# A change to a kernel

A Trainium2 kernel in raw Bass for eight cores. Each change is traced through the code before it is run; then its result is given, and at the end why.

## The inputs

From the reference program:

~~~python
kernel_name = 'mk_recurrent_d1_jaxref_1024_700f85'
~~~

The reference program's inputs, by name, type and shape, before any split over the cores:

~~~text
L0_attn_hidden_states: float32 [16, 2048, 1024]
L0_attn_Wq: float32 [1024, 1024]
L0_attn_Wk: float32 [1024, 1024]
L0_attn_Wv: float32 [1024, 1024]
L0_attn_Wc: float32 [1024, 1024]
L0_attn_terrace_mix: float32 [64]
L0_attn_index_decays: float32 [16, 64]
L0_attn_mega_decays: float32 [16]
L0_ffn_w_gate: int32 [3072, 1024]
L0_ffn_w_up: int32 [3072, 1024]
L0_ffn_w_down: int32 [1024, 3072]
~~~

## The kernel

This version passes the check below. Parts that the changes do not touch are left out, as marked.

~~~python
import numpy as np
import ml_dtypes
import concourse.bass as bass
import concourse.mybir as mybir
from concourse.bass_utils import run_bass_kernel_spmd
F32 = mybir.dt.float32
BF16 = mybir.dt.bfloat16
I32 = mybir.dt.int32
U8 = mybir.dt.uint8
AF = mybir.ActivationFunctionType
ALU = mybir.AluOpType
AXX = mybir.AxisListType.X
bf = ml_dtypes.bfloat16
NB, L, D, H, DH, SEG, R, NCH, FF = 2, 2048, 1024, 16, 64, 64, 32, 16, 3072
EPS_LN = 1e-5
EPS_W = 1e-5
NEG = -1e30
LN2 = 0.6931471805599453
C_TANH = 1.0 / 254.0
C_OUT = 0.5 / 127.0 ** 3
NHC = 24
PERM = [15 - j // 2 if j % 2 == 0 else j // 2 for j in range(16)]
POS = {c: j for j, c in enumerate(PERM)}
UNITS = [(0, 0, "W", 0, 0), (1, 1, "H", 15, 0), (2, 2, "H", 1, 0), (3, 0, "H", 15, 1), (4, 1, "H", 14, 0),
# ... lines 25 to 29 left out
UNIT_AT = {u[0]: u for u in UNITS}
PIECES = [u for u in UNITS if u[2] != "T"]
NPC = len(PIECES)
PIDX = {(k, c, a): x for x, (h, sl, k, c, a) in enumerate(PIECES)}
G_END = (PIDX[("H", 3, 0)] + 1, NPC)
CW = 576
def pcs_table():
    out = []
    for pos in range(16):
        c = PERM[pos]
        for part, k0, k1 in ((0, 0, min(8, c)), (1, 8, c)):
            for g in range(4):
                if k0 + g < k1:
                    out.append((pos, part, g, k0 // 4, (k1 - k0 - g + 3) // 4, k0 + g))
        if c > 0:
            out.append((pos, 2, (c - 1) % 4, (c - 1) // 4, 0, c - 1))
        out.append((pos, 3, c % 4, c // 4, 1, c))
    return out
PCS = pcs_table()
PCS_END = [max(x for x, u in enumerate(PCS) if u[2] == g) for g in range(4)]
E_OFF = {c: 64 * c * (c - 1) for c in range(16)}
E_LEN = 64 * 16 * 15
def piece_span(c, part):
    return (0, min(1024, 128 * c)) if part == 0 else (1024, 128 * c - 1024)
def vw_table():
    out = []
    for m in range(16):
        out.append((1, m, max(16, 2 * m + 1), 7 + m // 2, 9 + m // 2))
    for m in range(8):
        out.append((0, m, 0 if m == 0 else 2 * m + 1, 17 + m // 2, 23 + m // 4))
    return out
VW = vw_table()
NVW = len(VW)
NVB = 8
NWG = 4
SH = 12
HS_PCS = (31, 32, 34, 35)
HS_PCE, HS_W, HS_WE = 4, 5, 6
HS_KVE = (25, 17)
HS_Y = (28, 20)
HS_YE = (29, 21)
class Chain:
    def __init__(self, eng, sem):
        self.eng, self.sem, self.n = eng, sem, 0
        self.at = (sem, 0)
    def did(self, inst, sem=None, count=0):
        if sem is None:
            self.n += 1
            sem, count = self.sem, self.n
        inst.then_inc(sem, 1)
        self.at = (sem, count)
    def ready(self):
        self.after(self.at)
    def after(self, at):
        if at[1] > 0:
            self.eng.wait_ge(*at)
class K:
    def __init__(self):
        self.nc = nc = bass.Bass("TRN2", target_bir_lowering=False)
        self._declare_io()
        self._alloc_sbuf()
        self._alloc_psum()
        names = ["bar", "const", "su_a", "su_v", "su_p", "vself", "aself", "pself",
                 "wv", "wvr", "wst", "wc", "cl", "cs0", "cs1", "cs2", "cs3", "cd0", "cd1", "cd2", "cd3",
                 "st", "mv", "rs", "lnx", "lntr", "lncp", "xns",
                 "qk", "qe", "ke", "kt", "kte", "ve", "sq0", "sq1", "skt0", "skt1", "sv0", "sv1", "sv2",
                 "S", "mx", "ex", "df", "fx", "C", "rt", "ews", "ewt", "ewe", "pcs", "pce", "w", "we",
                 "vw", "kv", "kve", "y", "ye", "yo0", "yo1",
                 "ld0", "ld1", "lt0", "lt1", "lk0", "lk1",
# ... lines 99 to 101 left out
        self.sem = {n: nc.alloc_semaphore("s_" + n) for n in names}
    def _declare_io(self):
        nc = self.nc
        t = lambda n, s, d, k: nc.dram_tensor(n, s, d, kind=k).ap()
        ei = "ExternalInput"
        self.x = t("x", [NB, L, D], F32, ei)
        self.wqkT = t("wqkT", [8, 128, 2 * D], F32, ei)
        self.wvT = t("wvT", [128, 8 * D], F32, ei)
# ... lines 110 to 124 left out
        self.c_bd = t("c_bd", [128, 128], F32, ei)
        self.out = t("out", [NB, L, D], F32, "ExternalOutput")
        i = "Internal"
        self.scr_gu = t("scr_gu", [NHC, 128, 2048], BF16, i)
        self.scr_wd = t("scr_wd", [2, 128, NHC, 512], BF16, i)
        self.scr_qk = t("scr_qk", [8, 128, 2 * D], BF16, i)
        self.scr_v = t("scr_v", [128, 8 * D], BF16, i)
        self.xnD = t("xnD", [NB, 4, 128, 8 * 512], BF16, i)
        self.qD = t("qD", [NB, 8, 128, L], BF16, i)
        self.qtD = t("qtD", [NB, 8, 128, L], BF16, i)
        self.kD = t("kD", [NB, 8, 128, L], BF16, i)
        self.ktD = t("ktD", [NB, 8, 128, NCH * 128], BF16, i)
        self.vD = t("vD", [NB, 8, 128, NCH * 128], BF16, i)
        self.yD = t("yD", [NB, 8, 128, L], BF16, i)
        self.gD = t("gD", [NB, L, D], BF16, i)
    def _alloc_sbuf(self):
        nc = self.nc
        A = lambda n, s, d: nc.alloc_sbuf_tensor(n, s, d).ap()
# ... lines 143 to 163 left out
        SIZE = 201472
# ... lines 165 to 168 left out
        def carve(n, dt):
            o = self.at // width[dt]
            self.at += n * width[dt]
            assert self.at <= SIZE, (self.at, SIZE)
            return views[dt][:, o:o + n]
# ... lines 174 to 242 left out
    def _alloc_psum(self):
        nc = self.nc
        P = lambda n, s, d: nc.alloc_psum_tensor(n, s, d).ap()
        self.ps_s = P("ps_s", [128, 2048], F32)
        self.ps_xy = P("ps_xy", [128, 1024], F32)
        self.ps_pm = P("ps_pm", [128, 1024], F32)
        self.ps_x, self.ps_y = self.ps_xy[:, 0:512], self.ps_xy[:, 512:1024]
        self.ps_p, self.ps_m = self.ps_pm[:, 0:512], self.ps_pm[:, 512:1024]
        self.slot = [self.ps_s[:, 0:1024], self.ps_s[:, 1024:2048]]
        self.ps_mb = self.ps_m.bitcast(BF16)
        self.ps_pb = self.ps_p.bitcast(BF16)
        self.ring = (self.slot[0], self.slot[1], self.ps_p)
    def barrier(self, e, k):
        e.drain().then_inc(self.sem["bar"], 1)
        e.wait_ge(self.sem["bar"], 9 * (k // 2) + (5 if k % 2 == 0 else 9))
# ... lines 258 to 260 left out
            def _(t):
                self.pe_program(t)
            @blk.vector
            def _(v):
                self.dve_program(v)
            @blk.scalar
            def _(s):
                self.act_program(s)
            @blk.gpsimd
            def _(g):
                self.pool_program(g)
            @blk.sync
            def _(sy):
                self.sp_program(sy)
        return self.nc
    def wtile(self, kk):
        return (kk // 2) * 512 + (kk % 2) * 192
    def dup(self, t):
        return t.unsqueeze(2).broadcast_to([128, t.shape[1], 2])
    def pool_program(self, g):
# ... lines 281 to 291 left out
        g.dma_start(out=self.wv_sb, in_=self.wvT).then_inc(s["wv"], 16)
        for b in range(NB):
            if b > 0:
                self.pool_out(g, b - 1)
# ... lines 296 to 301 left out
            self.pool_main(g, b)
        self.pool_out(g, NB - 1)
    def pool_out(self, g, b):
        s = self.sem
        for lc in range(NCH):
            it = b * NCH + lc
            g.wait_ge(s["sx"], it + 1)
            g.wait_ge(s["fx%d" % (lc % 8)], 16 * (2 * b + lc // 8 + 1))
            g.tensor_tensor(out=self.xf[lc % 8], in0=self.tf[lc % 2], in1=self.xf[lc % 8],
                            op=ALU.add).then_inc(s["xo"], 1)
    def pool_gu(self, g, u):
        s = self.sem
        if u >= NWG:
            g.wait_ge(s["gu"], 2 * (u - NWG + 1))
            g.wait_ge(s["cs%d" % (u % NWG)], 16 * (u // NWG))
        g.dma_start(out=self.wgu[u % NWG], in_=self.wguT[u]).then_inc(s["lc%d" % (u % NWG)], 16)
    def pool_wd(self, g, dh):
        s = self.sem
        for q in range(4):
            if dh == 1:
                if q < 3:
                    g.wait_ge(s["wf"], q + 1)
                else:
                    g.wait_ge(s["dn"], 4)
                g.wait_ge(s["cd%d" % q], 16)
            g.dma_start(out=self.wd[:, 3072 * q:3072 * q + 3072].rearrange("p (u m) -> p u m", u=6),
                        in_=self.wdT[6 * q:6 * q + 6, :, 512 * dh:512 * dh + 512].rearrange("u p m -> p u m")
                        ).then_inc(s["pd%d" % q], 16)
    def pool_main(self, g, b):
        s = self.sem
        if b == 0:
            for u in range(NWG - 1):
                self.pool_gu(g, u)
            self.pool_wd(g, 0)
        for i in range(17):
            n = b * H + i
            for hs in range(32):
                kind, u, part = self.ffn_part(16 * i + hs // 2 - SH)
                if b == 0 and hs % 2 == 0:
                    if kind == "gu" and part == 1 and u + NWG - 1 < NHC:
                        self.pool_gu(g, u + NWG - 1)
                    if kind == "dn" and u == 3 and part == 1:
                        self.pool_wd(g, 1)
                if i < 16 and hs in (20, 22):
                    self.pool_ews(g, b, n, (hs - 20) // 2)
                if i > 0 and hs in (1, 3):
                    self.pool_ews(g, b, n - 1, 2 + hs // 2)
                if i == 16 and hs == 4:
                    g.wait_ge(s["pcs"], 4 * H * (b + 1))
                    g.dma_start(out=self.wc_sb.rearrange("p (c m) -> p c m", c=8),
                                in_=self.wcT).then_inc(s["wc"], 16)
                self.pool_ffn(g, b, i, hs)
    def ewt_at(self, n, q):
        return 768 * (q + 4 * (n % 2) if q < 2 else q)
    def pool_ews(self, g, b, n, q):
        s = self.sem
        gq = 4 * n + q
        g.wait_ge(s["rt"], 2 * n + q // 2 + 1)
        if gq - 2 >= 4 * b * H:
            g.wait_ge(s["ewt"], gq - 1)
        g.tensor_tensor(
            out=self.Ews[q % 2].rearrange("p (c m) -> p c m", c=4)[:, :, 64:256],
            in0=self.Ew[:, 1024 * q:1024 * q + 1024].rearrange("p (c m) -> p c m", c=4)[:, :, 64:256],
            in1=self.rt[q // 2][:, 4 * (q % 2):4 * (q % 2) + 4].unsqueeze(2).broadcast_to([128, 4, 192]),
            op=ALU.mult).then_inc(s["ews"], 1)
    def pool_ffn(self, g, b, i, hs):
        s = self.sem
        o = self.dn_done(i, hs)
        if o is None:
            return
        blk = o // 8
        O = 32 * b + o
        tc, dh = o % 4, (o % 8) // 4
        t0 = 512 * blk + 128 * tc
        g.wait_ge(s["g"], O + 1)
        g.dma_start(out=self.gD[b, t0:t0 + 128, 512 * dh:512 * dh + 512],
                    in_=self.g_st[o % 2]).then_inc(s["go%d" % (o % 2)], 16)
    def ffn_part(self, p):
        if p < 0 or p >= 256:
            return ("no", 0, 0)
        blk, G, q = p // 64, (p // 16 % 4) * 4 + p % 16 // 4, p % 4
        if G < 12:
            return ("gu", blk * NHC + 2 * G + q // 2, q % 2)
        return ("dn", blk * 8 + 2 * (G - 12) + q // 2, q % 2)
    def dn_done(self, i, hs):
        kind, u, part = self.ffn_part(i * 16 + hs // 2 - 1 - SH)
        return u if hs % 2 == 0 and kind == "dn" and part == 1 else None
    def sp_program(self, sy):
        s = self.sem
        for dst, src in ((self.id_sb, self.c_id), (self.tmr_sb, self.tm_row)):
            sy.dma_start(out=dst, in_=src).then_inc(s["const"], 16)
        for lc in range(6):
            self.sp_x(sy, 0, lc)
        for b in range(NB):
            if b == 0:
                self.sp_late(sy)
                self.sp_xn(sy, 0, 0)
            else:
                self.sp_out(sy, b - 1)
                sy.wait_ge(s["s"], NCH * b)
                sy.dma_start(out=self.wv_sb, in_=self.scr_v).then_inc(s["wvr"], 16)
                for p in range(4, 8):
                    self.sp_wqk(sy, p)
            for p in range(16):
                half, w = p // 8, 16 * b + p
                j = p % 2
                cols = slice(1024 * half, 1024 * half + 1024)
                sy.wait_ge(s["qe"], w + 1)
                sy.dma_start(out=self.qD[b, p % 8][:, cols], in_=self.q_st[j]).then_inc(s["sq%d" % j], 16)
                sy.dma_start(out=self.qtD[b, p % 8][:, cols], in_=self.qt_st[j]).then_inc(s["sq%d" % j], 16)
                sy.wait_ge(s["ke"], w + 1)
                sy.dma_start(out=self.kD[b, p % 8][:, cols], in_=self.k_st[j]).then_inc(s["sq%d" % j], 16)
                if p > 0:
                    self.sp_kt(sy, b, p - 1)
                if p in (1, 5, 9):
                    self.sp_xn(sy, b, (p + 3) // 4)
                if b == 0 and p >= 8:
                    sy.wait_ge(s["wp%d" % (p - 8)], 16)
                    sy.dma_start(out=self.scr_qk[p - 8], in_=self.wqk_sb[p - 8]).then_inc(s["wst"], 16)
# ... lines 421 to 446 left out
            self.barrier(sy, 2 * b + 1)
        self.sp_out(sy, NB - 1)
        for k in range(8):
            sy.wait_ge(s["fo%d" % k], 32 * NB)
    def sp_late(self, sy):
        s = self.sem
        for dst, src in ((self.half_sb, self.c_half), (self.hm_sb, self.c_hm), (self.hu_sb, self.c_hu),
                         (self.wm0_sb, self.c_wm0), (self.wm_sb, self.c_wm), (self.tw_col, self.tm_col),
                         (self.idc_sb, self.idec_c), (self.idr_sb, self.idec_r),
                         (self.mdr_sb, self.mdec_r), (self.pw_sb, self.c_pw), (self.bd_sb, self.c_bd)):
            sy.dma_start(out=dst, in_=src).then_inc(s["cl"], 16)
    def sp_wqk(self, sy, p):
        sy.dma_start(out=self.wqk_sb[p], in_=self.scr_qk[p]).then_inc(self.sem["wr%d" % p], 16)
    def sp_x(self, sy, b, lc):
        s = self.sem
        sy.dma_start(out=self.xin[lc % 6],
                     in_=self.x[b, lc * 128:lc * 128 + 128, :]).then_inc(s["x%d" % (lc % 6)], 16)
    def x_count(self, b, lc):
        return b * len(range(lc % 6, NCH, 6)) + lc // 6 + 1
    def sp_xf(self, sy, b, u):
        s = self.sem
        lc = self.out_chunk(u)
        if u >= 8:
            sy.wait_ge(s["fo%d" % (u % 8)], 16 * (2 * b + u // 8))
        sy.dma_start(out=self.xf[u % 8], in_=self.x[b, lc * 128:lc * 128 + 128, :]).then_inc(s["fx%d" % (u % 8)], 16)
    def sp_gf(self, sy, b, u):
        s = self.sem
        lc = self.out_chunk(u)
        if u >= 4:
            sy.wait_ge(s["sx"], b * NCH + u - 3)
        if u == 4:
            for j in range(2):
                sy.wait_ge(s["go%d" % j], 16 * 16 * (b + 1))
        sy.dma_start(out=self.gf[u % 4], in_=self.gD[b, lc * 128:lc * 128 + 128, :]).then_inc(s["fg%d" % (u % 4)], 16)
    def out_chunk(self, u):
        return (u + 8) % 16
    def sp_yf(self, sy, b, k):
        s = self.sem
        q = (k + 2) % 4
        if k >= 2:
            sy.wait_ge(s["s"], b * NCH + 4 * (k - 1))
        if k == 2:
            sy.wait_ge(s["yo0"], 32 * (b + 1) * H)
        sy.dma_start(out=self.yf[k % 2].rearrange("p (c m) -> p c m", c=8),
                     in_=self.yD[b].rearrange("c p m -> p c m")[:, :, 512 * q:512 * q + 512]
                     ).then_inc(s["fy%d" % (k % 2)], 16)
    def sp_out(self, sy, b):
        s = self.sem
        nxt = b + 1 if b + 1 < NB else None
        for u in range(4, 8):
            self.sp_xf(sy, b, u)
        for u in range(NCH):
# ... lines 499 to 501 left out
                self.sp_yf(sy, b, u // 4 + 1)
            if 8 <= u + 5 < NCH:
                self.sp_xf(sy, b, u + 5)
            if nxt is not None:
                if u >= 9 and u % 2 == 1:
                    self.sp_wqk(sy, u // 2 - 4)
                if u == 11:
                    self.sp_xn(sy, nxt, 0)
    def v_count(self, b, n, j):
        return b * len(range(j, NCH, 3)) + len(range(j, n, 3))
    def sp_xn(self, sy, b, q):
        s = self.sem
        sy.wait_ge(s["lncp"], b * NCH + 4 * q + 4)
        sy.dma_start(out=self.xnD[b, q].rearrange("p (c m) -> p c m", c=8),
                     in_=self.xn.rearrange("p (c m) -> p c m", c=8)[:, :, 512 * q:512 * q + 512]
                     ).then_inc(s["xns"], 16)
    def sp_kt(self, sy, b, p):
        s = self.sem
        sy.wait_ge(s["kte"], 16 * b + p + 1)
        cols = slice(1024 * (p // 8), 1024 * (p // 8) + 1024)
        sy.dma_start(out=self.ktD[b, p % 8][:, cols], in_=self.kt_st[p % 2]).then_inc(s["skt%d" % (p % 2)], 16)
    def sp_main(self, sy, b):
        s = self.sem
        self.sp_block(sy, b, 0)
        if b > 0:
            for u in range(NWG - 1):
                self.sp_gu(sy, b, u)
        for i in range(17):
            if i < 15:
                self.sp_heads(sy, b, i + 1)
            if i < 16:
                self.sp_qt(sy, b, i)
            for c in range(NCH):
                kind, u, part = self.ffn_part(16 * i + c - SH)
                if kind == "gu" and part == 0:
                    if u % NHC == 0 and u > 0:
                        self.sp_wd(sy, b, u // NHC, 0)
                    if u + NWG - 1 < 4 * NHC and not (b == 0 and u + NWG - 1 < NHC):
                        self.sp_gu(sy, b, u + NWG - 1)
                if b == 0:
                    self.sp_cast(sy, kind, u, part)
                if kind == "gu" and part == 1 and u % NHC == NHC - 1 and u // NHC < 3:
                    self.sp_block(sy, b, u // NHC + 1, after=u)
                if kind == "dn" and u % 8 == 3 and part == 1 and not (b == 0 and u < 8):
                    self.sp_wd(sy, b, u // 8, 1)
                if i == 16 and c == 2:
                    sy.wait_ge(s["S"], NPC * H * (b + 1))
                    for lc in range(4):
                        self.sp_xf(sy, b, lc)
                if i == 16 and c == 3 and b + 1 < NB:
                    sy.wait_ge(s["gu"], 2 * 4 * NHC * (b + 1))
                    for lc in range(6):
                        self.sp_x(sy, b + 1, lc)
                if i == 16 and c == 7:
                    sy.wait_ge(s["ewt"], 4 * H * (b + 1))
                    for j in range(2):
                        sy.wait_ge(s["go%d" % j], 16 * (16 * b + 12))
                    for u in range(4):
                        self.sp_gf(sy, b, u)
                if i == 16 and c == 11:
                    sy.wait_ge(s["yo1"], 32 * H * (b + 1))
                    for k in range(2):
                        self.sp_yf(sy, b, k)
    def sp_cast(self, sy, kind, u, part):
        s = self.sem
        if kind == "gu" and part == 1 and u < NHC:
            sy.wait_ge(s["lc%d" % (u % NWG)], 16 * (u // NWG + 1))
            sy.dma_start(out=self.scr_gu[u], in_=self.wgu[u % NWG]).then_inc(s["cs%d" % (u % NWG)], 16)
            if 4 <= u < 8:
                self.sp_wds(sy, u - 4, 0)
        if kind == "dn" and part == 0 and 4 <= u < 8:
            self.sp_wds(sy, u - 4, 1)
    def sp_wds(self, sy, q, dh):
        s = self.sem
        sy.wait_ge(s["pd%d" % q], 16 * (dh + 1))
        sy.dma_start(out=self.scr_wd[dh, :, 6 * q:6 * q + 6, :],
                     in_=self.wd[:, 3072 * q:3072 * q + 3072].rearrange("p (u m) -> p u m", u=6)
                     ).then_inc(s["cd%d" % q], 16)
    def sp_heads(self, sy, b, i):
        s = self.sem
        n = b * H + i
        j = i % 2
        if i >= 2:
            sy.wait_ge(s["S"], NPC * (n - 1))
        p, r0 = i // 2, 64 * (i % 2)
        for half in range(2):
            sy.dma_start(out=self.qd[j][64 * half:64 * half + 64, :],
                         in_=self.qD[b, p, r0:r0 + 64, :]).then_inc(s["ld%d" % j], 16)
            sy.dma_start(out=self.kd[j][64 * half:64 * half + 64, :],
                         in_=self.kD[b, p, r0:r0 + 64, :]).then_inc(s["ld%d" % j], 16)
    def sp_qt(self, sy, b, i):
        s = self.sem
        n = b * H + i
        j = i % 2
        p, r0 = i // 2, 64 * (i % 2)
        if i >= 2:
            sy.wait_ge(s["y"], 2 * (n - 1))
        for half in range(2):
            sy.dma_start(out=self.qtd[j][64 * half:64 * half + 64, :],
                         in_=self.qtD[b, p, r0:r0 + 64, :]).then_inc(s["lt%d" % j], 16)
        if i % 2 == 0:
            if i >= 4:
                sy.wait_ge(s["y"], 2 * (n - 2))
            sy.dma_start(out=self.kt[p % 2], in_=self.ktD[b, p]).then_inc(s["lk%d" % (p % 2)], 16)
            sy.dma_start(out=self.v[p % 2], in_=self.vD[b, p]).then_inc(s["lk%d" % (p % 2)], 16)
    def sp_gu(self, sy, b, u):
        s = self.sem
        U = 4 * NHC * b + u
        if U >= NWG:
            sy.wait_ge(s["gu"], 2 * (U - NWG + 1))
        if NHC <= U < NHC + NWG:
            sy.wait_ge(s["cs%d" % (U % NWG)], 16 * (NHC // NWG))
        sy.dma_start(out=self.wgu[U % NWG], in_=self.scr_gu[u % NHC]).then_inc(s["lw%d" % (U % NWG)], 16)
    def sp_block(self, sy, b, blk, after=None):
        s = self.sem
        if after is not None:
            sy.wait_ge(s["gu"], 2 * (4 * NHC * b + after + 1))
        sy.dma_start(out=self.xb, in_=self.xnD[b, blk]).then_inc(s["xb"], 16)
        if blk == 0 and b > 0:
            self.sp_wd(sy, b, 0, 0)
    def sp_wd(self, sy, b, blk, dh):
        s = self.sem
        B = 4 * b + blk
        for q in range(4):
            if dh == 0:
                if blk > 0 and q == 0:
                    sy.wait_ge(s["dn"], 8 * B)
            elif q < 3:
                sy.wait_ge(s["wf"], 3 * B + q + 1)
            else:
                sy.wait_ge(s["dn"], 8 * B + 4)
            if B == 1 and dh == 0:
                sy.wait_ge(s["cd%d" % q], 32)
            sy.dma_start(out=self.wd[:, 3072 * q:3072 * q + 3072].rearrange("p (u m) -> p u m", u=6),
                         in_=self.scr_wd[dh, :, 6 * q:6 * q + 6, :]).then_inc(s["wd%d" % q], 16)
    def act_program(self, a):
        s = self.sem
        ch = Chain(a, s["aself"])
        self.act_setup(a)
        for b in range(NB):
            if b == 0:
                for lc in range(8):
# ... lines 644 to 654 left out
        for u in range(NCH):
            self.act_ostore(a, NB - 1, u)
    def act_ostore(self, a, b, u):
        s = self.sem
        lc = self.out_chunk(u)
        a.wait_ge(s["xo"], b * NCH + u + 1)
        a.dma_start(out=self.out[b, lc * 128:lc * 128 + 128, :], in_=self.xf[u % 8]).then_inc(s["fo%d" % (u % 8)], 16)
# ... lines 662 to 681 left out
    def act_setup(self, a):
        s = self.sem
        a.wait_ge(s["const"], 16 * 2)
        a.activation(out=self.omt, in_=self.tmr_sb, func=AF.Sigmoid, scale=-1.0).then_inc(s["su_a"], 1)
    def act_decays(self, a):
        s = self.sem
        a.wait_ge(s["cl"], 16 * 11)
        a.activation(out=self.tw_col, in_=self.tw_col, func=AF.Sigmoid)
        a.activation(out=self.eid1, in_=self.idc_sb, func=AF.Exp)
        a.activation(out=self.idr_sb, in_=self.idr_sb, func=AF.Exp).then_inc(s["su_a"], 1)
        a.wait_ge(s["su_v"], 1)
        a.activation(out=self.mega, in_=self.lnm, func=AF.Exp).then_inc(s["su_a"], 1)
    def act_tpow(self, a, h):
        s = self.sem
        if h >= 2:
            a.wait_ge(s["su_v"], h)
        a.activation(out=self.tpow[h % 2], in_=self.pw_sb, func=AF.Exp,
                     scale=self.lnm[:, h:h + 1]).then_inc(s["su_a"], 1)
# ... lines 700 to 722 left out
    def act_kt(self, a, b, p):
        s = self.sem
        j, w = p % 2, 16 * b + p
        a.wait_ge(s["kt"], w + 1)
        if p >= 2:
            a.wait_ge(s["skt%d" % j], 16 * (w // 2))
        a.activation(out=self.kt_st[j], in_=self.ps_mb, func=AF.Copy).then_inc(s["kte"], 1)
    def unit(self, b, gi):
        return (self.slot[0], self.slot[1], self.ps_xy)[(gi + (0 if b == 0 else NCH)) % 3]
    def out_unit(self, lc):
        return (self.slot[0], self.slot[1], self.ps_xy)[lc % 3]
    def act_main(self, a, b):
        s = self.sem
        a.wait_ge(s["su_p"], 3 + b)
        for i in range(17):
            n = b * H + i
            for hs in range(32):
# ... lines 740 to 742 left out
                if i > 0:
                    self.act_second(a, n - 1, hs)
                    for jp in range(2):
                        if hs == HS_YE[jp] + 1:
                            self.act_ystore(a, b, n - 1, jp)
                if hs not in UNIT_AT:
                    continue
                h, sl, kind, c, part = UNIT_AT[hs]
# ... lines 751 to 774 left out
    def act_piece(self, a, n, c, part, sl):
        s = self.sem
        hp, j = n % 2, 16 * part + POS[c]
        m0, w = piece_span(c, part)
        e0 = E_OFF[c] + m0
        a.wait_ge(s["mx"], NPC * n + PIDX[("H", c, part)] + 1)
        a.activation(out=self.E[:, e0:e0 + w], in_=self.ring[sl][:, 0:w], func=AF.Exp,
                     bias=self.nm[hp][:, j:j + 1], accum_out=self.acc[hp][:, j:j + 1]).then_inc(s["ex"], 1)
    def act_factor(self, a, n, g):
        s = self.sem
        a.wait_ge(s["df"], 2 * n + g + 1)
        if n > 0:
            a.wait_ge(s["C"], 2 * (n - 1) + g + 1)
        a.activation(out=self.f[g], in_=self.diff[g], func=AF.Exp).then_inc(s["fx"], 1)
    def act_ewt(self, a, n, q):
        s = self.sem
        a.wait_ge(s["ewt"], 4 * n + q + 1)
        k = 2 * (n - 1) if q < 2 else 2 * n
        if k > 0:
            a.wait_ge(s["y"], k)
        o = self.ewt_at(n, q)
        a.activation(out=self.EwT[:, o:o + 768], in_=self.ps_pb[:, 0:768],
                     func=AF.Copy).then_inc(s["ewe"], 1)
# ... lines 798 to 802 left out
                a.wait_ge(s["w"], m)
            a.activation(out=self.pcs_sb, in_=self.ps_m, func=AF.Copy).then_inc(s["pce"], 1)
        if hs == HS_WE:
            a.wait_ge(s["w"], m + 1)
            if m > 0:
                a.wait_ge(s["vw"], NVW * m)
            a.activation(out=self.w2.rearrange("p (k t) -> p k t", t=2), in_=self.dup(self.ps_m),
                         func=AF.Copy).then_inc(s["we"], 1)
        for jp, end in ((1, 16), (0, 24)):
            if hs == HS_KVE[jp]:
                k = 2 * m + (1 if jp == 1 else 2)
                a.wait_ge(s["kv"], NVW * m + end)
                if m > 0:
                    a.wait_ge(s["y"], k - 2)
                a.activation(out=self.kv_sb[jp], in_=self.ps_m, func=AF.Copy).then_inc(s["kve"], 1)
        for jp in range(2):
            if hs == HS_YE[jp]:
                k = 2 * m + (1 if jp == 1 else 2)
                a.wait_ge(s["y"], k)
                if m > 0:
                    a.wait_ge(s["yo%d" % jp], 32 * m)
                a.activation(out=self.y_st[jp], in_=self.ps_m, func=AF.Copy).then_inc(s["ye"], 1)
    def act_ystore(self, a, b, m, jp):
        s = self.sem
        hh = m % H
        a.wait_ge(s["ye"], 2 * m + (1 if jp == 1 else 2))
        for half in range(2):
            t0 = 1024 * jp + 512 * half
            a.dma_start(out=self.yD[b, hh // 2, 64 * (hh % 2):64 * (hh % 2) + 64, t0:t0 + 512],
                        in_=self.y_st[jp][64 * half:64 * half + 64, :]).then_inc(s["yo%d" % jp], 16)
    def act_ffn(self, a, b, i, hs):
        s = self.sem
        if hs % 2 == 0:
            kind, u, part = self.ffn_part(16 * i + hs // 2 - SH)
            if kind == "gu" and part == 1:
                U = 4 * NHC * b + u
                a.wait_ge(s["gu"], 2 * U + 1)
                if U >= 2:
                    a.wait_ge(s["a"], 2 * (U - 2) + 1)
                a.activation(out=self.th[U % 2], in_=self.ps_x, func=AF.Tanh, scale=C_TANH).then_inc(s["th"], 1)
        o = self.dn_done(i, hs)
        if o is not None:
            O = 32 * b + o
            a.wait_ge(s["dn"], O + 1)
            if O > 0:
                a.wait_ge(s["g"], O)
            a.activation(out=self.t2, in_=(self.ps_x if o % 2 == 0 else self.ps_y), func=AF.Tanh,
                         scale=0.5 * C_OUT).then_inc(s["t2"], 1)
    def dve_program(self, v):
        ch = Chain(v, self.sem["vself"])
        for b in range(NB):
            if b == 0:
                for lc in range(4):
                    self.dve_stats(v, ch, b, lc)
                self.dve_rstd(v, ch, b, 0)
                for lc in range(4, 8):
                    self.dve_stats(v, ch, b, lc)
                    self.dve_xn(v, ch, b, lc - 4)
                self.dve_rstd(v, ch, b, 1)
                for lc in range(4, 8):
                    self.dve_xn(v, ch, b, lc)
                for lc in range(8, 12):
                    self.dve_stats(v, ch, b, lc)
                self.dve_rstd(v, ch, b, 2)
            else:
                for lc in range(2):
                    self.dve_stats(v, ch, b, lc)
# ... lines 870 to 885 left out
        for lc in range(NCH):
            self.dve_out(v, ch, NB - 1, lc)
    def dve_decays(self, v, ch):
        s = self.sem
        def op(inst):
            ch.did(inst)
            ch.ready()
# ... lines 893 to 912 left out
    def dve_T4(self, v, ch, h):
        s = self.sem
        v.wait_ge(s["su_a"], 4 + h)
        ch.did(v.tensor_tensor(out=self.tnrm.rearrange("p (j r) -> p j r", j=4),
                               in0=self.bd_sb.rearrange("p (j r) -> p j r", j=4),
                               in1=self.norm[:, 32 * h:32 * h + 32].unsqueeze(1).broadcast_to([128, 4, 32]),
                               op=ALU.mult))
        ch.ready()
        ch.did(v.tensor_tensor(out=self.T4[:, 128 * h:128 * h + 128], in0=self.tpow[h % 2], in1=self.tnrm,
                               op=ALU.mult), s["su_v"], 2 + h)
        ch.ready()
    def dve_stats(self, v, ch, b, lc):
        s = self.sem
        k, q = lc % 4, lc // 4
        mv = self.mv[q % 2]
        v.wait_ge(s["x%d" % (lc % 6)], 16 * self.x_count(b, lc))
        bn = self.bn[:, 12 * k:12 * k + 12]
        ch.ready()
        ch.did(v.bn_stats(out=bn[:, 0:6], in_=self.xin[lc % 6][:, 0:512]))
        ch.did(v.bn_stats(out=bn[:, 6:12], in_=self.xin[lc % 6][:, 512:1024]))
        ch.ready()
        ch.did(v.bn_aggr(out=mv[:, 2 * k:2 * k + 2], in_=bn))
# ... lines 935 to 948 left out
    def ln_bank(self, lc):
        return self.ps_mb if lc < 8 and lc % 2 == 1 else self.ps_pb
    def dve_xn(self, v, ch, b, lc):
        s = self.sem
        it = b * NCH + lc
        xnv = self.xn.rearrange("p (c m) -> p c m", c=8)
        v.wait_ge(s["lntr"], it + 1)
        if b > 0 and lc == 0:
            v.wait_ge(s["xns"], 64 * b)
        ch.did(v.tensor_copy(out=xnv[:, :, lc * 128:lc * 128 + 128],
                             in_=self.ln_bank(lc).rearrange("p (c m) -> p c m", c=8)), s["lncp"], it + 1)
# ... lines 960 to 1026 left out
    def dve_window(self, v, ch, n, q, sl):
        s = self.sem
        x = PIDX[("W", q, 0)]
        v.wait_ge(s["S"], NPC * n + x + 1)
        ps = self.ring[sl].rearrange("p (k m) -> p k m", k=2)[:, :, 0:384].rearrange("p k (j m) -> p k j m", j=2)
        ch.did(v.tensor_reduce(out=self.nm[n % 2][:, 32 + 4 * q:36 + 4 * q].rearrange("p (k j) -> p k j", k=2),
                               in_=ps, axis=AXX, op=ALU.max, negate=True), s["mx"], NPC * n + x + 1)
        self.at_max = ch.at
    def dve_piece(self, v, ch, n, c, part, sl):
        s = self.sem
        x = PIDX[("H", c, part)]
        j = 16 * part + POS[c]
        m0, w = piece_span(c, part)
        v.wait_ge(s["S"], NPC * n + x + 1)
        ch.did(v.tensor_reduce(out=self.nm[n % 2][:, j:j + 1], in_=self.ring[sl][:, 0:w], axis=AXX, op=ALU.max,
                               negate=True), s["mx"], NPC * n + x + 1)
        self.at_max = ch.at
    def group(self, t, g, k):
        return t.rearrange("p (t j) -> p t j", j=16)[:, 0:k, 8 * g:8 * g + 8]
    def dve_nmin(self, v, ch, n, g):
        ch.after(self.at_max)
        ch.did(v.tensor_reduce(out=self.nmin, in_=self.group(self.nm[n % 2], g, 3).rearrange("p t j -> p j t"),
                               axis=AXX, op=ALU.min))
        self.at_nmin = ch.at
    def dve_diff(self, v, ch, n, g):
        s = self.sem
        ch.after(self.at_nmin)
        if n > 0:
            v.wait_ge(s["fx"], 2 * (n - 1) + g + 1)
        ch.did(v.tensor_tensor(out=self.diff[g].rearrange("p (t j) -> p t j", t=3),
                               in0=self.nmin.unsqueeze(1).broadcast_to([128, 3, 8]),
                               in1=self.group(self.nm[n % 2], g, 3), op=ALU.subtract), s["df"], 2 * n + g + 1)
    def dve_facc(self, v, ch, n, g):
        s = self.sem
        v.wait_ge(s["fx"], 2 * n + g + 1)
        v.wait_ge(s["ex"], NPC * n + G_END[g])
        ch.did(v.tensor_tensor(out=self.facc.rearrange("p (t j) -> p t j", t=3),
                               in0=self.f[g].rearrange("p (t j) -> p t j", t=3),
                               in1=self.group(self.acc[n % 2], g, 3), op=ALU.mult))
        self.at_facc = ch.at
    def dve_Z(self, v, ch, n, g):
        ch.after(self.at_facc)
        ch.did(v.reduce_sum(out=self.acc[n % 2][:, 48 + 8 * g:56 + 8 * g],
                            in_=self.facc.rearrange("p (t j) -> p j t", t=3), axis=AXX))
        self.at_Z = ch.at
    def dve_rr(self, v, ch, n, g):
        ch.after(self.at_Z)
        ch.did(v.reciprocal(out=self.rr.rearrange("p (t j) -> p t j", t=2),
                            in_=self.acc[n % 2].rearrange("p (t j) -> p t j", t=4)[:, 2:4, 8 * g:8 * g + 8]))
        self.at_rr = ch.at
    def dve_rt(self, v, ch, n, g):
        s = self.sem
        ch.after(self.at_rr)
        if n > 0:
            v.wait_ge(s["ews"], 4 * (n - 1) + 2 * g + 2)
        ch.did(v.tensor_scalar_mul(out=self.rt[g], in0=self.rr[:, 0:8], scalar1=self.tw_col), s["rt"], 2 * n + g + 1)
    def dve_fr(self, v, ch, n, g):
        ch.after(self.at_rr)
        ch.did(v.tensor_tensor(out=self.fr.rearrange("p (t j) -> p t j", t=3),
                               in0=self.f[g].rearrange("p (t j) -> p t j", t=3),
                               in1=self.rr[:, 8:16].unsqueeze(1).broadcast_to([128, 3, 8]), op=ALU.mult))
        self.at_fr = ch.at
# ... lines 1089 to 1095 left out
        fr = self.fr.rearrange("p (t i u) -> p t i u", t=3, u=2)
        eid = self.eid2[:, 2 * h:2 * h + 2].unsqueeze(1).unsqueeze(1).broadcast_to([128, 3, 4, 2])
        for odd, k, o in ((0, 62, 30 + 248 * g), (1, 66, 32 + 264 * g)):
            inst = v.tensor_tensor(out=Cv[:, :, o:o + 4 * k].rearrange("p t (i k) -> p t i k", k=k)[:, :, :, 0:2],
                                   in0=fr[:, :, :, odd].unsqueeze(3).broadcast_to([128, 3, 4, 2]), in1=eid,
                                   op=ALU.mult)
            if odd == 0:
                ch.did(inst)
        ch.did(inst, s["C"], 2 * n + g + 1)
    def dve_vw(self, v, ch, m, hs):
        s = self.sem
        p = (m % H) // 2
        vo = 64 * (m % 2)
        for k, (jp, M, lo, at, on_pe) in enumerate(VW):
            if at != hs:
                continue
            n = NVW * m + k
            if k == 0:
                v.wait_ge(s["we"], m + 1)
                if m % 2 == 0:
                    v.wait_ge(s["lk%d" % (p % 2)], 32 * ((m // H) * 4 + p // 2 + 1))
            if n >= NVB:
                v.wait_ge(s["kv"], n - NVB + 1)
            nr = 16 * jp + 16 - lo
            w = self.w2.rearrange("p (k r t) -> p k r t", k=16, t=2)[:, M, lo:lo + nr, :]
            vv = self.v[p % 2][:, 128 * M + vo:128 * M + vo + 64].rearrange("p (e t) -> p e t", t=2)
            ch.did(v.tensor_tensor(out=self.vwb[n % NVB][:, (lo - 16 * jp) * 64:1024]
                                   .rearrange("p (r e t) -> p r e t", e=32, t=2),
                                   in0=w.unsqueeze(2).broadcast_to([128, nr, 32, 2]),
                                   in1=vv.unsqueeze(1).broadcast_to([128, nr, 32, 2]), op=ALU.mult),
                   s["vw"], n + 1)
    def dve_ffn(self, v, ch, b, i, hs):
        s = self.sem
        p = i * 16 + hs // 2 - SH
        if hs % 2 == 1:
            kind, u, part = self.ffn_part(p)
            if kind == "gu" and part == 1:
                U = 4 * NHC * b + u
                v.wait_ge(s["th"], U + 1)
                ch.ready()
                ch.did(v.scalar_tensor_tensor(out=self.ag, in0=self.th[U % 2], scalar=1.0, in1=self.ps_x,
                                              op0=ALU.add, op1=ALU.mult), s["a"], 2 * U + 1)
        if hs % 2 == 0:
            kind, u, part = self.ffn_part(p - 1)
            if kind == "gu" and part == 1:
                U = 4 * NHC * b + u
                v.wait_ge(s["gu"], 2 * U + 2)
                if u % NHC == 0 and U > 0:
                    v.wait_ge(s["dn"], 8 * (U // NHC))
                ch.ready()
                ch.did(v.tensor_tensor(out=self.h[:, 512 * (u % NHC):512 * (u % NHC) + 512], in0=self.ag,
                                       in1=self.ps_y, op=ALU.mult), s["a"], 2 * U + 2)
        o = self.dn_done(i, hs)
        if o is not None:
            O = 32 * b + o
            v.wait_ge(s["t2"], O + 1)
            if o >= 2 or b > 0:
                v.wait_ge(s["go%d" % (o % 2)], 16 * (O // 2))
            ch.did(v.scalar_tensor_tensor(out=self.g_st[o % 2], in0=self.t2, scalar=1.0,
                                          in1=(self.ps_x if o % 2 == 0 else self.ps_y), op0=ALU.add, op1=ALU.mult),
                   s["g"], O + 1)
    def dve_out(self, v, ch, b, lc):
        s = self.sem
        it = b * NCH + lc
        v.wait_ge(s["s"], it + 1)
        v.wait_ge(s["fg%d" % (lc % 4)], 16 * (4 * b + lc // 4 + 1))
        if lc >= 2:
            v.wait_ge(s["xo"], it - 1)
        ch.did(v.scalar_tensor_tensor(out=self.tf[lc % 2], in0=self.out_unit(lc), scalar=0.5 * C_OUT,
                                      in1=self.gf[lc % 4], op0=ALU.mult, op1=ALU.mult), s["sx"], it + 1)
    def pe_program(self, t):
        s = self.sem
        t.wait_ge(s["const"], 16 * 2)
        for b in range(NB):
            if b == 0:
                for lc in range(8):
# ... lines 1172 to 1182 left out
            self.barrier(t, 2 * b + 1)
        t.wait_ge(s["wc"], 16 * NB)
        for lc in range(NCH):
            self.pe_out(t, NB - 1, lc)
    def pe_ln(self, t, b, lc):
        s = self.sem
        it = b * NCH + lc
        t.wait_ge(s["lnx"], it + 1)
        k = it if lc >= 8 else it - 1
        if lc >= 2 and k > 0:
            t.wait_ge(s["lncp"], k)
        for dc in range(8):
            mm = t.matmul(self.ln_bank(lc)[:, dc * 128:dc * 128 + 128], self.xt[lc % 2][:, dc * 128:dc * 128 + 128],
                          self.id_sb, start=True, stop=True, is_transpose=True)
        mm.then_inc(s["lntr"], 1)
# ... lines 1198 to 1212 left out
    def unit_freed(self, t, b, gi):
        s = self.sem
        if gi < 0:
            if b > 0:
                t.wait_ge(s["sx"], b * NCH + gi + 1)
        elif gi >= 32:
            t.wait_ge(s["ve"], b * NCH + gi - 31)
        elif gi % 2 == 0:
            t.wait_ge(s["qe"], 16 * b + gi // 2 + 1)
        else:
            t.wait_ge(s["ke"], 16 * b + gi // 2 + 1)
# ... lines 1224 to 1260 left out
    def pe_kt(self, t, b, p):
        s = self.sem
        w = 16 * b + p
        t.wait_ge(s["ke"], w + 1)
        if p > 0:
            t.wait_ge(s["kte"], w)
        for c in range(8):
            mm = t.matmul(self.ps_mb[:, c * 128:c * 128 + 128],
                          self.k_st[p % 2][:, 128 * c:128 * c + 128], self.id_sb,
                          start=True, stop=True, is_transpose=True)
        mm.then_inc(s["kt"], 1)
# ... lines 1272 to 1300 left out
    def slot_free(self, t, n, hs):
# ... lines 1302 to 1304 left out
        before = [u for u in UNITS[:x] if u[1] == sl]
        nb = n
        if not before:
            before, nb = [u for u in UNITS if u[1] == sl], n - 1
        h, sl, kind, c, part = before[-1]
# ... lines 1310 to 1335 left out
    def pe_piece(self, t, n, c, part, sl):
# ... lines 1337 to 1341 left out
        for k in range((w + 511) // 512):
            rb = 64 * k
            e = min(512, w - 512 * k)
            mm = t.matmul(ps[:, 512 * k:512 * k + e], qd[rb:rb + 64, 128 * c:128 * c + 128],
                          kd[rb:rb + 64, m0 + 512 * k:m0 + 512 * k + e], start=True,
                          stop=not (masked and 512 * k + e == w))
        if masked:
            rb = 64 * ((w - 1) // 512)
            mm = t.matmul(ps[:, w - 64:w], self.hu_sb[rb:rb + 64, :], self.hm_sb[rb:rb + 64, :], start=False, stop=True)
        mm.then_inc(s["S"], 1)
    def pe_pcs(self, t, n, q):
        s = self.sem
        t.wait_ge(s["C"], 2 * n + q // 2 + 1)
        if q == 0:
            if n % H > 0:
                t.wait_ge(s["ye"], 2 * n)
            t.matmul(self.ps_m, self.zero_sb, self.T4[:, 0:512], start=True, stop=False)
        for x, (pos, part, g, o, nk, kb) in enumerate(PCS):
            if pos // 4 != q:
                continue
# ... lines 1362 to 1380 left out
        h, sl, kind, c, part = [u for u in UNITS[:x] if u[1] == 2][-1]
# ... lines 1382 to 1395 left out
    def pe_second(self, t, b, m, hs):
# ... lines 1397 to 1400 left out
        if hs == HS_W:
# ... lines 1402 to 1405 left out
            mm.then_inc(s["w"], 1)
        for k, (jp, M, lo, at, on_pe) in enumerate(VW):
            if on_pe != hs:
                continue
# ... lines 1410 to 1427 left out
                self.pe_y(t, b, m, jp)
    def pe_y(self, t, b, m, jp):
        s = self.sem
        h = m % H
        p = h // 2
        vo = 64 * (m % 2)
        v = self.v[p % 2]
        ew = self.EwT
        k = 2 * m + (1 if jp == 1 else 2)
        t.wait_ge(s["kve"], k)
        t.wait_ge(s["ewe"], 4 * m + 4)
        if jp == 1:
            t.wait_ge(s["lt%d" % (m % 2)], 32 * (8 * b + (m % H) // 2 + 1))
        for rr in range(8):
            for half in range(2):
                r = 16 * jp + 8 * half + rr
                rb = 64 * half
                t.matmul(self.ps_m[rb:rb + 64, 64 * rr:64 * rr + 64], self.kv_sb[jp][rb:rb + 64, 64 * rr:64 * rr + 64],
                         self.qtd[m % 2][rb:rb + 64, 64 * r:64 * r + 64], start=rr == 0, stop=False,
                         tile_position=(rb, rb))
        for kk in range(4):
            for half in range(2):
                c = 8 * jp + 4 * half + kk
                o = self.ewt_at(m, POS[c] // 4) + 192 * (POS[c] % 4)
                rb = 64 * half
                if c > 0:
                    t.matmul(self.ps_m[rb:rb + 64, 128 * kk:128 * kk + 64], v[:, 128 * (c - 1) + vo:128 * (c - 1) + vo + 64],
                             ew[:, o:o + 64], start=False, stop=False, tile_position=(0, rb))
                mm = t.matmul(self.ps_m[rb:rb + 64, 128 * kk:128 * kk + 128], v[:, 128 * c + vo:128 * c + vo + 64],
                              ew[:, o + 64:o + 192], start=False, stop=kk == 3, tile_position=(0, rb))
        mm.then_inc(s["y"], 1)
    def pe_ffn(self, t, b, i, hs):
        s = self.sem
        kind, u, part = self.ffn_part(16 * i + hs // 2 - SH)
        half = hs % 2
        if kind == "no":
            return
        if kind == "gu":
            U = 4 * NHC * b + u
            uu, blk = u % NHC, u // NHC
            if half == 0:
                if part == 0:
                    if U < NHC:
                        t.wait_ge(s["lc%d" % (U % NWG)], 16 * (U // NWG + 1))
                    else:
                        t.wait_ge(s["lw%d" % (U % NWG)], 16 * ((U - NHC) // NWG + 1))
                    if uu == 0:
                        t.wait_ge(s["xb"], 16 * (4 * b + blk + 1))
                if uu == 0 and U > 0:
                    t.wait_ge(s["g"], 8 * (4 * b + blk) - 1 + part)
                elif U > 0:
                    t.wait_ge(s["a"], 2 * U - 1 + part)
            ps = self.ps_x if part == 0 else self.ps_y
            for dc in range(4 * half, 4 * half + 4):
                mm = t.matmul(ps, self.wgu[U % NWG][:, 1024 * part + 128 * dc:1024 * part + 128 * dc + 128],
                              self.xb[:, 512 * dc:512 * dc + 512], start=dc == 0, stop=dc == 7)
            if half == 1:
                mm.then_inc(s["gu"], 1)
            return
        O = 32 * b + u
        o, blk = u % 8, u // 8
        tc, dh = o % 4, o // 4
        ps = self.ps_x if o % 2 == 0 else self.ps_y
        q = 2 * part + half
        if q == 0:
            if o < 2:
                t.wait_ge(s["a"], 2 * NHC * (4 * b + blk + 1))
            else:
                t.wait_ge(s["g"], O - 1)
        if tc == 0:
            if 4 * b + blk == 0:
                t.wait_ge(s["pd%d" % q], 16 * (dh + 1))
            else:
                t.wait_ge(s["wd%d" % q], 16 * (2 * (4 * b + blk - 1) + dh + 1))
        for hc in range(6 * q, 6 * q + 6):
            mm = t.matmul(ps, self.h[:, 512 * hc + 128 * tc:512 * hc + 128 * tc + 128],
                          self.wd[:, 512 * hc:512 * hc + 512], start=hc == 0, stop=hc == 23)
        if q == 3:
            mm.then_inc(s["dn"], 1)
        elif o == 3:
            mm.then_inc(s["wf"], 1)
# ... lines 1509 to 1526 left out
def _tiles(w):
    n_out, n_in = w.shape
    return np.ascontiguousarray(w.reshape(n_out, n_in // 128, 128).transpose(2, 1, 0))
# ... lines 1530 to 1553 left out
~~~

## The check

Each version is built for the chip and then run in the instruction-level simulator with its race detector on. The run must end, and the outputs must be finite and agree with the reference within bounds. A version can fail by a data race, a semaphore race, a deadlock, NaN or inf, wrong values, a read of memory that it has not written, or a refusal by the build. The simulator fills memory that was never written with NaN and refuses most reads of bytes that still belong to an earlier tile. The race detector takes semaphore waits and drains, with what follows from them, as order. Queue order serves between TensorE's matmuls and transposes, except in the row-tile case below; on another engine it does not order a compute instruction's write after an earlier compute instruction's read, whatever the distance. It also counts as data races, when nothing orders them, two engines on one PSUM bank and 32-partition quadrant, reads included; two matmuls from different row tiles of one tiling mode into one bank and quadrant; and two Pool instructions in which different Q7 cores both read or both write the same 16 partitions, the cores being counted from each operand's start partition. A wait on an engine's compute instruction covers its earlier compute instructions. Most reads of SBUF or PSUM bytes last written under another tensor's name are refused, padding included.

## Change 1, to the kernel above

~~~diff
--- before.py
+++ after.py
@@ -62,7 +62,8 @@
 NVW = len(VW)
 NVB = 8
 NWG = 4
-SH = 12
+IDLE = [0, 1, 2, 3] + [16 * i + 8 for i in range(1, 13)]
+FFN_AT = {c: k for k, c in enumerate(c for c in range(272) if c not in IDLE)}
 HS_PCS = (31, 32, 34, 35)
 HS_PCE, HS_W, HS_WE = 4, 5, 6
 HS_KVE = (25, 17)
@@ -336,7 +337,7 @@
         for i in range(17):
             n = b * H + i
             for hs in range(32):
-                kind, u, part = self.ffn_part(16 * i + hs // 2 - SH)
+                kind, u, part = self.ffn_part(16 * i + hs // 2)
                 if b == 0 and hs % 2 == 0:
                     if kind == "gu" and part == 1 and u + NWG - 1 < NHC:
                         self.pool_gu(g, u + NWG - 1)
@@ -346,7 +347,7 @@
                     self.pool_ews(g, b, n, (hs - 20) // 2)
                 if i > 0 and hs in (1, 3):
                     self.pool_ews(g, b, n - 1, 2 + hs // 2)
-                if i == 16 and hs == 4:
+                if i == 16 and hs == 17:
                     g.wait_ge(s["pcs"], 4 * H * (b + 1))
                     g.dma_start(out=self.wc_sb.rearrange("p (c m) -> p c m", c=8),
                                 in_=self.wcT).then_inc(s["wc"], 16)
@@ -376,15 +377,16 @@
         g.wait_ge(s["g"], O + 1)
         g.dma_start(out=self.gD[b, t0:t0 + 128, 512 * dh:512 * dh + 512],
                     in_=self.g_st[o % 2]).then_inc(s["go%d" % (o % 2)], 16)
-    def ffn_part(self, p):
-        if p < 0 or p >= 256:
+    def ffn_part(self, slot):
+        if slot not in FFN_AT:
             return ("no", 0, 0)
+        p = FFN_AT[slot]
         blk, G, q = p // 64, (p // 16 % 4) * 4 + p % 16 // 4, p % 4
         if G < 12:
             return ("gu", blk * NHC + 2 * G + q // 2, q % 2)
         return ("dn", blk * 8 + 2 * (G - 12) + q // 2, q % 2)
     def dn_done(self, i, hs):
-        kind, u, part = self.ffn_part(i * 16 + hs // 2 - 1 - SH)
+        kind, u, part = self.ffn_part(i * 16 + hs // 2 - 1)
         return u if hs % 2 == 0 and kind == "dn" and part == 1 else None
     def sp_program(self, sy):
         s = self.sem
@@ -532,7 +534,7 @@
             if i < 16:
                 self.sp_qt(sy, b, i)
             for c in range(NCH):
-                kind, u, part = self.ffn_part(16 * i + c - SH)
+                kind, u, part = self.ffn_part(16 * i + c)
                 if kind == "gu" and part == 0:
                     if u % NHC == 0 and u > 0:
                         self.sp_wd(sy, b, u // NHC, 0)
@@ -548,11 +550,11 @@
                     sy.wait_ge(s["S"], NPC * H * (b + 1))
                     for lc in range(4):
                         self.sp_xf(sy, b, lc)
-                if i == 16 and c == 3 and b + 1 < NB:
+                if i == 16 and c == 8 and b + 1 < NB:
                     sy.wait_ge(s["gu"], 2 * 4 * NHC * (b + 1))
                     for lc in range(6):
                         self.sp_x(sy, b + 1, lc)
-                if i == 16 and c == 7:
+                if i == 16 and c == 9:
                     sy.wait_ge(s["ewt"], 4 * H * (b + 1))
                     for j in range(2):
                         sy.wait_ge(s["go%d" % j], 16 * (16 * b + 12))
@@ -833,7 +835,7 @@
     def act_ffn(self, a, b, i, hs):
         s = self.sem
         if hs % 2 == 0:
-            kind, u, part = self.ffn_part(16 * i + hs // 2 - SH)
+            kind, u, part = self.ffn_part(16 * i + hs // 2)
             if kind == "gu" and part == 1:
                 U = 4 * NHC * b + u
                 a.wait_ge(s["gu"], 2 * U + 1)
@@ -1126,7 +1128,7 @@
                    s["vw"], n + 1)
     def dve_ffn(self, v, ch, b, i, hs):
         s = self.sem
-        p = i * 16 + hs // 2 - SH
+        p = i * 16 + hs // 2
         if hs % 2 == 1:
             kind, u, part = self.ffn_part(p)
             if kind == "gu" and part == 1:
@@ -1458,7 +1460,7 @@
         mm.then_inc(s["y"], 1)
     def pe_ffn(self, t, b, i, hs):
         s = self.sem
-        kind, u, part = self.ffn_part(16 * i + hs // 2 - SH)
+        kind, u, part = self.ffn_part(16 * i + hs // 2)
         half = hs % 2
         if kind == "no":
             return
~~~

### Trace

1. The hunks in order.
 - Constants: `SH = 12` goes. `IDLE` holds slots 0 to 3 and `16 * i + 8` for i = 1..12. `FFN_AT` numbers the other slots of 0..271.
 - `pool_main`: slot argument loses `- SH`, which moves wguT and wdT loads. The `wc_sb` load moves from hs 4 to hs 17 of i = 16.
 - `ffn_part`: takes a slot and looks up `FFN_AT`. `dn_done` asks for slot `i * 16 + hs // 2 - 1`.
 - `sp_main`: slot argument; the `sp_x` refill moves from c 3 to 8, and the first `sp_gf` loads from c 7 to 9.
 - `act_ffn`, `dve_ffn`, `pe_ffn`: slot argument only. PSUM ps_x and ps_y, and semaphores gu, th, a, dn, t2, g, go0, go1, wf are touched through timing.

2. Table size. The idle slots are 0, 1, 2, 3 and 24, 40, ..., 200: 4 + 12 = 16. So 272 - 16 = 256 slots remain, and parts 0..255 all have one. First trips: slot 4 is p = 0 and slot 5 is p = 1. Middle: slot 23 is p = 19, slot 24 is idle, slot 25 is p = 20. After slot 200 the offset is 16, so slot 201 is p = 185 and slot 271 is p = 255. No part is lost from PE: its slots 16i + hs//2 with i = 0..16 run 0..271.

3. Does an idle slot between two parts break the DVE follow-up? For a gu unit, the a increments come at the odd half of the part 1 slot and at the even half of the next slot (`self.ffn_part(p - 1)`). If the next slot is idle, DVE still asks about the slot before it, so `s["a"], 2 * U + 2` is issued there. For a dn unit, `dn_done` asks about slot - 1 likewise. A gap in the middle is harmless: consumers look up by slot, not by p.

4. Could the gap separate part 0 and part 1 of one unit? Slot 24 follows p = 19, where 19 % 4 = 3, a part 1; slot 40 follows slot 39, p = 34, whose q is 2, part 0. Its part 1 comes at slot 41, p = 35. ACT waits `a.wait_ge(s["gu"], 2 * U + 1)` in slot 41, and PE produced that count by slot 39. ps_x is kept meanwhile, because the next gu part 0 waits on a. Counts hold.

5. The ends of the loops are next. Part 255: blk 3, G = 15, q = 3, so `("dn", 24 + 6 + 1, 1)`, unit u = 31, part 1. Its slot is 271, which is i = 16, hs 30 and 31. PE issues hc 12..23 there; q = 3 at hs 31 increments dn to 32 for b = 0.
 Who finishes unit 31? `dn_done` must return 31, so `i * 16 + hs // 2 - 1` must equal 271. At i = 16 the greatest hs is 31: 256 + 15 - 1 = 270. Equality needs i = 17, hs = 0. In the earlier version the last part sat at slot 267, found at hs 24 of i = 16.

6. Is there a pass at i = 17 on the consuming engines? `pool_main` is printed in full: `for i in range(17)` and `for hs in range(32)`, with `self.pool_ffn(g, b, i, hs)` as the last statement and nothing after the loops. So Pool never stores unit 31 to gD. The loop of `act_main` is also printed as `range(17)` by 32. The body of `dve_main` is left out, so whether DVE has an extra call is not claimed. The Pool omission alone decides the count.

7. What waits on that store? Odd units use go1. Units 1, 3, ..., 29 give 15 DMAs, 15 × 16 = 240 for b = 0. `sp_gf` at u == 4 has `sy.wait_ge(s["go%d" % j], 16 * 16 * (b + 1))`, which is 256. The only printed increment of go1 is the one in `pool_ffn`, and Pool's next call of it is in the b = 1 main loop. The exact call of `sp_gf` for u = 4 lies in the partly omitted `sp_out`, so a second, independent chain is taken.

8. Batch 1. ACT skips unit 31 in the printed loop, so t2 stands at 31. For O = 32, ACT first does `a.wait_ge(s["g"], O)`, 32. g is incremented only by DVE after `v.wait_ge(s["t2"], O + 1)`; for O = 31 that needs t2 >= 32, and ACT gives no such increment before its own wait on g. So g stops at 31. Earlier still, PE in its first gu of b = 1 with part 1 waits `8 * (4 * b + blk) - 1 + part` = 32 on g. It never arrives, so PE stops at the latest there. If DVE does have an extra call for 31, it blocks on t2 >= 32 instead. Both cases stick.

9. Remaining places. The `wc_sb` load at hs 17 waits pcs >= 64 for b = 0; pcs of the last head is issued by the PE before hs 17 of i = 16, so the wait can be met. Which bytes `wc_sb` shares is in `_alloc_sbuf`, left out. The c 8 wait gu >= 192 is met: the last gu is p = 239 at slot 255, before i = 16. The c 9 wait go >= 192 covers units 0..23, whose parts end at p = 223, slot 239. These waits close. Starting four slots in rather than twelve is guarded in the first batch for wgu by lc, for xb by the xb semaphore and for wd by pd, each waited on in `pe_ffn`.

10. DMA loads keep full multiples of 16 per semaphore, so counts stay meaningful as the Trainium skill's DMA page requires; no new operand shape or engine appears, so the build has nothing new to refuse.

11. Weighing. The gaps and moved loads close on their waits, with buffer aliasing unseen. The end of the table does not close: the last dn part takes the very last slot, and its finish would come in a slot past the loop. The missing go1 (240 of 256) and g (31 of 32) leave waits that nothing can meet, on every schedule. The forecast is a hang, with SP or PE waiting for ever after the first batch's main loop.

Verdict before the run: it deadlocks (chance of passing: 3 in 100).

### Result

The version deadlocked.

~~~text
DeadlockException: Deadlock detected!
simulate(): machine quiescent with 5 timeline(s) still parked — deadlock:
  Core 0: PL waits for DVE, DVE waits for PE, PE waits for ACT, ACT waits for PL.
  Core 0: PL is stuck at I-33044 (EventSemaphore, just before kernel.py:311): s_sx (Sem189) is 3 and must be >= 4. DVE I-24480 (TensorScalarPtr, kernel.py:1166) would add 1, but comes 3 instructions after I-24477, where DVE is stuck; 28 more instructions would add to it.
  Core 0: DVE is stuck at I-24477 (EventSemaphore, just before kernel.py:1166): s_s (Sem188) is 3 and must be >= 4. PE I-10392 (Matmult, kernel.py:1210) would add 1, but comes 25 instructions after I-10367, where PE is stuck; 28 more instructions would add to it.
  Core 0: PE is stuck at I-10367 (EventSemaphore, just before kernel.py:1197): s_lnx (Sem124) is 16 and must be >= 17. ACT I-30189 (Activation, kernel.py:677) would add 1, but comes 1 instruction after I-30188, where ACT is stuck; 15 more instructions would add to it.
  Core 0: ACT is stuck at I-30188 (EventSemaphore, just before kernel.py:677): s_go1 (Sem176) is 240 and must be >= 256. PL I-33133 (DMACopy, kernel.py:378) would add 16, but comes 89 instructions after I-33044, where PL is stuck; 14 more instructions would add to it.
  Core 0: SP is stuck at I-34033 (EventSemaphore, just before kernel.py:482): s_go1 (Sem176) is 240 and must be >= 256. PL I-33133 (DMACopy, kernel.py:378) would add 16, but comes 89 instructions after I-33044, where PL is stuck; 14 more instructions would add to it.
~~~

## Trying a fix

Steps 5 to 7 found this fault: unit 31 ends in slot 271, while `dn_done` reaches only slot 270. Hence s_go1 at 240, short of 256, for ACT and SP. A repair must leave slot 271 free; the gap at slot 200 pays for it, all finishing loops staying as written.

~~~diff
--- before.py
+++ after.py
@@ -63,5 +63,5 @@
 NVB = 8
 NWG = 4
-IDLE = [0, 1, 2, 3] + [16 * i + 8 for i in range(1, 13)]
+IDLE = [0, 1, 2, 3] + [16 * i + 8 for i in range(1, 12)] + [271]
 FFN_AT = {c: k for k, c in enumerate(c for c in range(272) if c not in IDLE)}
 HS_PCS = (31, 32, 34, 35)
~~~

Sixteen idle slots still leave 256 parts. Part 255 moves to slot 270, and `dn_done(16, 30)` returns 31, so t2, g and the last go1 increment follow inside the loops. The last gu part lands in slot 254, and the last `sp_wd` at c 6, before the moved loads at c 8 and c 9. The risk is the second batch, which the hang hid, and buffer aliasing in left-out lines; the first batch's main loop already ran with nearly this order. Chance of passing: 88 in 100.

The patched version passed the check.

The pass confirms that unit 31 now finishes inside the loops in both batches and that buffer reuse raises no fault in the simulator; the patched version was not run on a chip. The patch cures the fault and adds no wait. It gives up the gap at slot 200, and the parts from 185 to 255 each run one slot earlier. No other printed place needs mending. The moved loads at c 8, c 9 and hs 17 were not tested alone.

## Why change 1 failed

The rule is that a wait for a full count needs every increment to be issued, and an increment found one slot after its work needs that slot inside the loops, or a call after them that makes up for it. It comes from `dn_done` and the printed loops. Before the change `SH = 12` left four slots after the last part. A chip would hang too: the Trainium skill's page on hangs names unsatisfiable semaphore waits as a cause (not run).

The trace in hindsight. Steps 5 to 7 decided it. Step 8 is wrong in "ACT first does `a.wait_ge(s["g"], O)`": `act_ffn` first waits `s["dn"], O + 1`, which is 33. Its batch 1 chain was not reached, since the engines stopped earlier. Step 9 is wrong in "whose parts end at p = 223, slot 239": unit 23 ends at p = 191, slot 207, so the wait is still met. Step 8 also assumed the left-out calls in `act_main`. The run settles step 7's doubt about the call for u = 4: SP did stop at that wait.

To carry over. When a change re-slots work whose completion is looked up one slot later, check that the last item's lookup slot still lies inside every consumer's loop or is handled after it, and count the completion increments against the final waits.
